# A change to a kernel

A Trainium2 kernel in Tile. Each change is traced through the code before it is run; then its result is given, and at the end why.

## The inputs

From the reference program:

~~~python
kernel_name = 'mk_decoder_postln_d1_seqx_r4_461b4e'
~~~

The reference program's inputs, by name, type and shape:

~~~text
x: float32 [8, 256, 256]
ctx_1024: float32 [8, 256, 256]
L0_attn_diff: float32 [4, 256, 256]
L0_attn_h_in_proj_w: float32 [1024, 256]
L0_attn_h_conv_w: float32 [512, 4]
L0_attn_h_conv_b: float32 [512]
L0_attn_h_x_proj_w: float32 [48, 512]
L0_attn_h_dt_proj_w: float32 [512, 16]
L0_attn_h_dt_proj_b: float32 [512]
L0_attn_h_A_log: float32 [512, 16]
L0_attn_h_D_param: float32 [512]
L0_attn_h_out_proj_w: float32 [256, 512]
L0_attn_d_in_proj_w: float32 [1024, 256]
L0_attn_d_conv_w: float32 [512, 4]
L0_attn_d_conv_b: float32 [512]
L0_attn_d_x_proj_w: float32 [48, 512]
L0_attn_d_dt_proj_w: float32 [512, 16]
L0_attn_d_dt_proj_b: float32 [512]
L0_attn_d_A_log: float32 [512, 16]
L0_attn_d_D_param: float32 [512]
L0_attn_d_out_proj_w: float32 [256, 512]
L0_xattn_Wq: float32 [256, 256]
L0_xattn_bq: float32 [256]
L0_xattn_Wk: float32 [256, 256]
L0_xattn_bk: float32 [256]
L0_xattn_Wv: float32 [256, 256]
L0_xattn_bv: float32 [256]
L0_xattn_Wo: float32 [256, 256]
L0_xattn_bo: float32 [256]
L0_xattn_W1: float32 [256, 1024]
L0_xattn_b1: float32 [1024]
L0_xattn_W2: float32 [1024, 256]
L0_xattn_b2: float32 [256]
L0_xattn_ln1_g: float32 [256]
L0_xattn_ln1_b: float32 [256]
L0_xattn_ln2_g: float32 [256]
L0_xattn_ln2_b: float32 [256]
L0_ffn_router_w: float32 [160, 256]
L0_ffn_expert_bias: float32 [160]
L0_ffn_w_gate: float32 [160, 128, 256]
L0_ffn_w_down: float32 [160, 256, 128]
L0_ffn_w_gate_shared: float32 [128, 256]
L0_ffn_w_down_shared: float32 [256, 128]
~~~

## The kernel

This version passes the check below. Parts that the changes do not touch are left out, as marked.

~~~python
from contextlib import ExitStack
import concourse.bass as bass
import concourse.tile as tile
from concourse import mybir
from concourse.bass_types import dram_disjoint_views
from concourse.masks import make_identity
from concourse._compat import with_exitstack
F32 = mybir.dt.float32
AF = mybir.ActivationFunctionType
ALU = mybir.AluOpType
AX = mybir.AxisListType
P = 128
B, S, D = 8, 256, 256
KD = D // P
TT = S // P
DI = 512
KI = DI // P
NS = 16
RK = 16
NTAP = 4
FF = 1024
KF = FF // P
NE = 160
TOPK = 8
ROUTED_SCALE = 2.5
EPS = 1e-5
NR = 4
NG = NS // NR
CH = P // NR
NC = DI // CH
NP = NC // 2
PAIRS = 4
LEAD = 3
NT = 512
T = B * S
NTT = T // P
FIRST_ROWS = 5
FIRST = 56
LANES = 8
MOST = -(-(T * TOPK // P + NE) // LANES) * LANES
FEW = 32
PER = P // FEW
SHARED = 18
USUAL = T * TOPK // P + 2 * LANES - FIRST
CAP = 1600
OVER = -(-(T * TOPK // P + T * TOPK // CAP) // LANES) * LANES
FILLS = 16
W = D + 2
BIG = 1 << 20
C_CONVW = 0
C_CONVB = C_CONVW + KI * NTAP
C_DTB = C_CONVB + KI
C_D = C_DTB + KI
C_ALOG = C_D + KI
C_BQ = C_ALOG + NC * NG
C_BK = C_BQ + KD
# ... lines 57 to 59 left out
C_BV = C_H1 + KD
C_END = C_BV + KD
R_BO, R_B2, R_G1, R_H1, R_G2, R_H2 = (i * D for i in range(6))
R_EB = 6 * D
R_END = R_EB + NE
@with_exitstack
def decoder_layer(
    ctx: ExitStack,
    tc: tile.TileContext,
    x: bass.AP,
# ... lines 70 to 85 left out
):
    nc = tc.nc
    PSUM = bass.MemoryType.PSUM
    I32 = mybir.dt.int32
    keep = ctx.enter_context(tc.tile_pool(name="keep", bufs=1))
    pools = {}
    small = ctx.enter_context(tc.tile_pool(name="small", bufs=4))
    dram = ctx.enter_context(tc.tile_pool(name="dram", bufs=1, space=bass.MemoryType.DRAM))
    ident = keep.tile([P, P], F32, name="ident")
    make_identity(nc, ident)
    eps = keep.tile([P, 1], F32, name="eps")
    nc.vector.memset(eps, EPS)
    x3_d = dram.tile([T, D], F32, name="x3_d")
    x3t_d = dram.tile([P, KD, B * S], F32, name="x3t_d")
    y_d = dram.tile([T * TOPK, D], F32, name="y_d")
    pairs_d = dram.tile([NE * CAP, W], F32, name="pairs_d")
    over_d = dram.tile([NE * (T - CAP), W], F32, name="over_d")
    info_d = dram.tile([P, NTT, TOPK, 2], F32, name="info_d")
    pair_views = dram_disjoint_views(pairs_d, NTT * TOPK + 1)
    over_views = dram_disjoint_views(over_d, NTT * TOPK)
    y_views = dram_disjoint_views(y_d, FIRST + MOST + OVER + SHARED)
    so_far = keep.tile([P, NE], F32, name="so_far")
    nc.gpsimd.iota(so_far, pattern=[[T // P, NE]], base=0, channel_multiplier=0, allow_small_or_imprecise_dtypes=True)
    tiny = keep.tile([P, 1], F32, name="tiny")
    nc.vector.memset(tiny, 1e-9 / ROUTED_SCALE)
    expert_no = keep.tile([P, NE], F32, name="expert_no")
    nc.gpsimd.iota(expert_no, pattern=[[1, NE]], base=0, channel_multiplier=0, allow_small_or_imprecise_dtypes=True)
    part_no = keep.tile([P, 1], F32, name="part_no")
    nc.gpsimd.iota(part_no, pattern=[[0, 1]], base=0, channel_multiplier=1, allow_small_or_imprecise_dtypes=True)
    few_no = keep.tile([P, 1], F32, name="few_no")
    for q in range(PER):
        nc.vector.tensor_scalar_add(few_no[q * FEW : (q + 1) * FEW], part_no[q * FEW : (q + 1) * FEW], float(-q * FEW))
    minus_one = keep.tile([P, 1], F32, name="minus_one")
    nc.vector.memset(minus_one, -1.0)
    turn = keep.tile([P, 2, -(-MOST // P)], I32, name="turn")
    nc.gpsimd.iota(turn, pattern=[[0, 2], [P, turn.shape[-1]]], base=0, channel_multiplier=1)
    nc.vector.tensor_single_scalar(turn[:, 0, :], turn[:, 0, :], LANES - 1, op=ALU.bitwise_and)
    nc.vector.tensor_single_scalar(turn[:, 1, :], turn[:, 1, :], LANES.bit_length() - 1, op=ALU.logical_shift_right)
    lane_step = keep.tile([P, 2, turn.shape[-1]], F32, name="lane_step")
    nc.vector.tensor_copy(lane_step, turn)
    ones = keep.tile([P, P], F32, name="ones")
    nc.vector.memset(ones, 1.0)
    before_me = keep.tile([P, P], F32, name="before_me")
    nc.gpsimd.affine_select(
        out=before_me, in_=ones, pattern=[[1, P]], compare_op=ALU.is_gt, fill=0.0, base=0, channel_multiplier=-1
    )
    def bank(name):
        return pools["ps"].tile([P, NT], F32, tag="ps", name=name)
    in_act = [""]
    def tables(name):
        if in_act[0] != name:
            nc.scalar.preload_act_table_set(name)
        in_act[0] = name
    def exps():
        tables("natural_log_exp_and_others")
    silus = "silu_and_others"
    def moments(src, name):
        n = src.shape[1]
        st = small.tile([P, n, 6], F32, tag="st", name=f"st_{name}")
        mv = small.tile([P, n, 2], F32, tag="mv", name=f"mv_{name}")
        for c in range(n):
            nc.vector.bn_stats(st[:, c, :], src[:, c, :])
        for c in range(n):
            nc.vector.bn_aggr(mv[:, c, :], st[:, c, :])
        return mv
    def normed(dst, src, mv, name):
        n = src.shape[1]
        rs = small.tile([P, n], F32, tag="rs", name=f"rs_{name}")
        nm = small.tile([P, n], F32, tag="nm", name=f"nm_{name}")
        nb = small.tile([P, n], F32, tag="nb", name=f"nb_{name}")
        exps()
        nc.scalar.activation(rs, mv[:, :, 1], AF.Ln, bias=eps)
        nc.scalar.activation(rs, rs, AF.Exp, scale=-0.5)
        nc.scalar.activation(nm, mv[:, :, 0], AF.Identity, scale=-1.0)
        for c in range(n):
            nc.scalar.activation(nb[:, c : c + 1], nm[:, c : c + 1], AF.Identity, scale=rs[:, c : c + 1])
        for c in range(n):
            nc.scalar.activation(
                dst[:, c, :], src[:, c, :], AF.Identity, bias=nb[:, c : c + 1], scale=rs[:, c : c + 1]
            )
    def layernorm(dst, src, name):
        normed(dst, src, moments(src, name), name)
    def turned(src, name):
        pt = bank(f"pt_{name}").rearrange("p (k t) -> p k t", k=KD)
        for k in range(KD):
            for c in range(TT):
                nc.tensor.transpose(pt[:, k, c * P : (c + 1) * P], src[:, c, k * P : (k + 1) * P], ident)
        return pt
    def mid(row, n):
        return row[:, None, :].to_broadcast([P, n, row.shape[-1]])
    lst = ctx.enter_context(tc.tile_pool(name="lst", bufs=1))
    with ExitStack() as first:
        wts = first.enter_context(tc.tile_pool(name="wts", bufs=1))
        scan = ctx.enter_context(ExitStack())
        m1 = scan.enter_context(tc.tile_pool(name="m1", bufs=1, side="right"))
        m2 = scan.enter_context(tc.tile_pool(name="m2", bufs=2, side="right"))
        m4 = scan.enter_context(tc.tile_pool(name="m4", bufs=PAIRS, side="right"))
        m5 = scan.enter_context(tc.tile_pool(name="m5", bufs=5, side="right"))
        pools["ps"] = first.enter_context(tc.tile_pool(name="ps_rest", bufs=2, space=PSUM))
        ps_head = scan.enter_context(tc.tile_pool(name="ps_head", bufs=1, space=PSUM, side="right"))
        held = scan.enter_context(tc.tile_pool(name="held", bufs=1, space=PSUM, side="right"))
        a1 = first.enter_context(tc.tile_pool(name="a1", bufs=1))
        a2 = first.enter_context(tc.tile_pool(name="a2", bufs=2))
        dr = first.enter_context(tc.tile_pool(name="dr", bufs=2, space=bass.MemoryType.DRAM))
        def weight(src, k, n, name):
            t = wts.tile([P, k, n], F32, name=name)
            nc.sync.dma_start(t, src.rearrange("(k p) n -> p k n", p=P))
            return t
        xt = wts.tile([P, KD, S], F32, name="xt")
        def load_x(b):
            nc.sync.dma_start(xt, x_t[:, b, :].rearrange("(k p) t -> p k t", p=P))
        cv = wts.tile([P, C_END], F32, name="cv")
        nc.sync.dma_start(cv, cols)
        load_x(0)
        in_x = weight(in_w[0], KD, DI, "in_x")
        in_z = weight(in_w[1], KD, DI, "in_z")
        xp_sb = weight(xp_w, KI, RK + 2 * NS, "xp_sb")
        dt_sb = wts.tile([RK, DI], F32, name="dt_sb")
        nc.sync.dma_start(dt_sb, dt_w)
        out_sb = weight(out_w, KI, D, "out_sb")
        rv = wts.tile([P, R_END], F32, name="rv")
        nc.sync.dma_start(rv, rows.partition_broadcast(P))
        wq, wk, wv, wo = (weight(attn_w[i], KD, D, f"attn_w{i}") for i in range(4))
        w1_sb = weight(w1, KD, FF, "w1_sb")
        w2_sb = weight(w2, KF, D, "w2_sb")
        rt_sb = weight(router, KD, NE, "rt_sb")
        no_pair = a1.tile([P, TOPK, W], F32, tag="rows8_1", name="no_pair")[:, 0, :]
        nc.vector.memset(no_pair, 0.0)
        nc.vector.memset(no_pair[:, D : D + 1].bitcast(I32), BIG)
        nc.scalar.dma_start(y_d[0:1, 0:1], no_pair[0:1, 0:1])
        def fill(i):
            n = NE // FILLS
            v = pairs_d.rearrange("(e p) w -> p e w", e=NE)[:P, i * n : (i + 1) * n, :]
            nc.scalar.dma_start(v, no_pair[:, None, :].to_broadcast([P, n, W]))
        na = wts.tile([P, NC * NG], F32, name="na")
        exps()
# ... lines 222 to 224 left out
        diag = wts.tile([P, KI, P], F32, name="diag")
        for k in range(KI):
            nc.vector.tensor_scalar_mul(diag[:, k, :], ident, cv[:, C_D + k : C_D + k + 1])
        over = wts.tile([P, CH], F32, name="over")
        nc.vector.tensor_add(over, ident[:, :CH], ident[:, CH : 2 * CH])
        for r in range(2, NR):
            nc.vector.tensor_add(over, over, ident[:, r * CH : (r + 1) * CH])
        decay = [held.tile([P, NG // 2, S], F32, name=f"decay{j}") for j in range(2)]
        for t in decay:
            nc.vector.memset(t[:, :, 0:1], 0.0)
        states = held.tile([P, NG, S], F32, name="states")
        states_f = states.rearrange("p g t -> p (g t)")
        ya = held.tile([P, 2, S], F32, name="ya")
        def head(b, made):
            t = made["t"] = {}
            def bank(name):
                return ps_head.tile([P, NT], F32, tag="ps_head", name=name)
# ... lines 242 to 284 left out
        def projected(bank, b, w, j, name):
            pj = bank(f"{name}_{b}_{j}").rearrange("p (e t) -> p e t", e=2)
            for e in range(2):
                o = (2 * j + e) * P
                for k in range(KD):
                    nc.tensor.matmul(pj[:, e, :], w[:, k, o : o + P], xt[:, k, :], start=(k == 0), stop=(k == KD - 1))
            return pj
        def tap_now(b, j, t):
            if j == 0:
                t["u"] = m2.tile([P, KI, S], F32, tag="u", name=f"u_{b}")
            for e in range(2):
                k = 2 * j + e
                nc.scalar.activation(
                    t["u"][:, k, :], t["pj", j][:, e, :], AF.Identity, bias=cv[:, C_CONVB + k : C_CONVB + k + 1],
                    scale=cv[:, C_CONVW + (k + 1) * NTAP - 1 : C_CONVW + (k + 1) * NTAP],
                )
        def taps_before(b, j, e, t):
            k, u = 2 * j + e, t["u"]
            for i in range(NTAP - 1):
                late = NTAP - 1 - i
                nc.vector.scalar_tensor_tensor(
                    u[:, k, late:], t["pj", j][:, e, : S - late],
                    cv[:, C_CONVW + k * NTAP + i : C_CONVW + k * NTAP + i + 1], u[:, k, late:], ALU.mult, ALU.add,
                )
        def gate_part(b, j, pz, t):
            if j == 0:
                t["sz"] = m2.tile([P, KI, S], F32, tag="sz", name=f"sz_{b}")
            nc.scalar.copy(t["sz"][:, 2 * j : 2 * j + 2, :], pz)
        def steps_b_c(bank, b, t):
            px = bank(f"px_{b}")
            for k in range(KI):
                nc.tensor.matmul(
                    px[: RK + 2 * NS, :S], xp_sb[:, k, :], t["u"][:, k, :], start=(k == 0), stop=(k == KI - 1)
                )
            return px
        def b_c(b, t, made):
            t["xd"] = m1.tile([RK + 2 * NS, S], F32, tag="xd", name=f"xd_{b}")
            nc.scalar.copy(t["xd"], t["px"][: RK + 2 * NS, :S])
            bc_d = dr.tile([2, NS, S], F32, tag="bc_d", name=f"bc_d_{b}")
            nc.sync.dma_start(bc_d.rearrange("a n t -> (a n) t"), t["xd"][RK:, :])
            made["bc"] = [m2.tile([P, NG, S], F32, tag=f"bc{a}", name=f"bc{a}_{b}") for a in range(2)]
            made["bc_d"] = bc_d
            for n in ("v", "e", "delta"):
                t[n] = m1.tile([P, KI, S], F32, tag=n, name=f"{n}_{b}")
            t["spread_d"] = dr.tile([2, DI, S], F32, tag="spread_d", name=f"spread_d_{b}")
        def wider(bank, b, j, t):
            pd = bank(f"pd_{b}_{j}").rearrange("p (e t) -> p e t", e=2)
            for i in range(2):
                k = 2 * j + i
                nc.tensor.matmul(pd[:, i, :], dt_sb[:, k * P : (k + 1) * P], t["xd"][:RK, :], start=True, stop=True)
            return pd
        def with_bias(b, k, pd, t):
            nc.scalar.activation(t["v"][:, k, :], pd, AF.Identity, bias=cv[:, C_DTB + k : C_DTB + k + 1])
        def exp_of(part, t):
            nc.scalar.activation(t["e"][:, part], t["e"][:, part], AF.Exp, scale=-1.0)
            nc.scalar.activation(t["delta"][:, part], t["e"][:, part], AF.Identity, bias=ones[:, 0:1])
        def rounding(part, t):
            e = t["e"][:, part]
            nc.vector.scalar_tensor_tensor(e, t["delta"][:, part], 1.0, e, ALU.subtract, ALU.subtract)
        def log_of(part, t):
            tables("natural_log")
            nc.scalar.activation(t["delta"][:, part], t["delta"][:, part], AF.Ln)
            exps()
        def step_sizes(part, t):
            delta = t["delta"][:, part]
            nc.vector.scalar_tensor_tensor(delta, t["v"][:, part], 0.0, delta, ALU.max, ALU.add)
        def spread_out(b, part, t, made, eng):
            eng.tensor_mul(t["v"][:, part], t["delta"][:, part], t["u"][:, part])
            for a, n in enumerate(("delta", "v")):
                d = t["spread_d"][a].rearrange("(k p) t -> p k t", p=P)
                nc.sync.dma_start(d[:, part], t[n][:, part])
            made.setdefault("spread", [])
            made.update(u=t["u"], spread_d=t["spread_d"], spread_to=part.stop)
            if "sz" in t:
                made["sz"] = t["sz"]
        def warm(n):
            for _ in range(n):
                nc.tensor.matmul(states[:, 0, :P], ident, ones, start=True, stop=True)
        def first_head(made):
            t = made["t"] = {}
# ... lines 365 to 392 left out
        def first_gate(made):
            t = made["t"]
            for j in range(KI // 2):
                yield 1 + 3 * j, 1
                pz = projected(bank, 0, in_z, j, "pz")
                yield 3 + 3 * j, 0
                gate_part(0, j, pz, t)
            load_x(1)
            tables(silus)
            nc.scalar.activation(t["sz"], t["sz"], AF.Silu)
            exps()
            made["sz"] = t["sz"]
        def rows_of(b, a, made):
            for r in range(NR):
                nc.sync.dma_start(
                    made["bc"][a][r * CH : (r + 1) * CH],
                    made["bc_d"][a].rearrange("(g r) t -> r g t", r=NR)[r].partition_broadcast(CH),
                )
        def spread(b, j, made):
            both = []
            for a, name in enumerate(("spread_delta", "spread_du")):
                t = m4.tile([P, 2, S], F32, tag=name, name=f"{name}_{b}_{j}")
                for r in range(NR):
                    nc.sync.dma_start(
                        t[r * CH : (r + 1) * CH],
                        made["spread_d"][a, 2 * j * CH : 2 * (j + 1) * CH, :].rearrange("(q i) t -> i q t", i=CH),
                    )
                both.append(t)
            made["spread"].append(both)
        def product(b, n, made):
            g = m4.tile([P, NG, S], F32, tag="g", name=f"g_{b}_{n}")
            nc.gpsimd.tensor_mul(g, made["bc"][0], mid(made["spread"][n // 2][1][:, n % 2, :], NG))
            made[n] = g.rearrange("p g t -> p (g t)")
        def decays(b, n, made, j):
            delta = made["spread"][n // 2][0]
            for e in range(NG // 2):
                g = j * (NG // 2) + e
                nc.scalar.activation(
                    decay[j][:, e, 1:], delta[:, n % 2, 1:], AF.Exp,
                    scale=na[:, n * NG + g : n * NG + g + 1],
                )
        def scans(b, n, made, j):
            part = slice(j * NT, (j + 1) * NT)
            nc.vector.tensor_tensor_scan(
                states_f[:, part], decay[j].rearrange("p g t -> p (g t)"), made[n][:, part], 0.0,
                ALU.mult, ALU.add,
            )
        def read_out(b, n, made):
            h = m5.tile([P, NG, S], F32, tag="h", name=f"h_{b}_{n}")
            nc.vector.tensor_mul(h, states, made["bc"][1])
            made["h", n] = h
        def summed(b, k, made):
            nc.tensor.matmul(
                ya[:, k % 2, :], diag[:, k, :], made["u"][:, k, :], start=True, stop=False, skip_group_check=True
            )
            hs = [made.pop(("h", k * NR + q)) for q in range(NR)]
            for g in range(NG):
                for q in range(NR):
                    nc.tensor.matmul(
                        ya[q * CH : (q + 1) * CH, k % 2, :], over, hs[q][:, g, :],
                        start=False, stop=(g == NG - 1), skip_group_check=True, tile_position=(0, q * CH),
                    )
        def gated(k, made):
            nc.vector.tensor_mul(made["sz"][:, k, :], made["sz"][:, k, :], ya[:, k % 2, :])
        def fetched(b):
            xn = a2.tile([P, TT, D], F32, tag="xn", name=f"xn_{b}")
            nc.sync.dma_start(xn, x[b].rearrange("(c p) d -> p c d", p=P))
            ct = a1.tile([P, KD, S], F32, tag="ct", name=f"ct_{b}")
            nc.sync.dma_start(ct, cx_t[:, b, :].rearrange("(k p) t -> p k t", p=P))
            cn = a2.tile([P, TT, D], F32, tag="cn", name=f"cn_{b}")
            nc.sync.dma_start(cn, cx[b].rearrange("(c p) d -> p c d", p=P))
            return xn, ct, cn
        def rest(b, sz, xn, ct, cn):
            def projected(w, src, name):
                pp = bank(f"p{name}_{b}").rearrange("p (m t) -> p m t", m=KD)
                for m in range(KD):
                    for k in range(KD):
                        nc.tensor.matmul(
                            pp[:, m, :], w[:, k, m * P : (m + 1) * P], src[:, k, :], start=(k == 0), stop=(k == KD - 1)
                        )
                return pp
            def biased(dst, pp, bias):
                for m in range(KD):
                    nc.scalar.activation(dst[:, m, :], pp[:, m, :], AF.Identity, bias=cv[:, bias + m : bias + m + 1])
                return dst
# ... lines 478 to 494 left out
            early = a1.tile([P, 4, KD, S], F32, tag="early", name=f"early_{b}")
# ... lines 496 to 512 left out
            x1t = a1.tile([P, KD, S], F32, tag="x1t", name=f"x1t_{b}")
# ... lines 514 to 530 left out
            top = small.tile([P, TT], F32, tag="top", name=f"top_{b}")
# ... lines 532 to 534 left out
            total = small.tile([P, TT], F32, tag="total", name=f"total_{b}")
# ... lines 536 to 556 left out
            at = a1.tile([P, KD, S], F32, tag="x1t", name=f"at_{b}")
# ... lines 558 to 576 left out
            x2t = a1.tile([P, KD, S], F32, tag="x2t", name=f"x2t_{b}")
# ... lines 578 to 585 left out
            ht = a1.tile([P, KF, S], F32, tag="ht", name=f"ht_{b}")
# ... lines 587 to 621 left out
            x3 = a1.tile([P, TT, D], F32, tag="x2t", name=f"x3_{b}")
            normed(x3, x2, mv, f"x3_{b}")
            nc.sync.dma_start(x3_d[b * S : (b + 1) * S, :].rearrange("(c p) d -> p c d", p=P), x3)
            rows8 = [a1.tile([P, TOPK, W], F32, tag=f"rows8_{c}", name=f"rows8_{b}_{c}") for c in range(TT)]
# ... lines 626 to 630 left out
            xt = a1.tile([P, KD, S], F32, tag="x3t", name=f"x3t_{b}")
# ... lines 632 to 642 left out
            pr = a1.tile([P, TT, NE], F32, tag="pr", name=f"pr_{b}")
# ... lines 644 to 647 left out
            chosen = a1.tile([P, TT, NE], F32, tag="chosen", name=f"chosen_{b}")
            best = small.tile([P, TT, TOPK], F32, tag="best", name=f"best_{b}")
            which = small.tile([P, TT, TOPK], mybir.dt.uint32, tag="which", name=f"which_{b}")
            whichf = small.tile([P, TT, TOPK], F32, tag="whichf", name=f"whichf_{b}")
            den = small.tile([P, TT], F32, tag="den", name=f"den_{b}")
# ... lines 653 to 677 left out
            info = small.tile([P, TT, TOPK, 2], F32, tag="info", name=f"info_{b}")
            place = small.tile([P, TT, TOPK], F32, tag="place", name=f"place_{b}")
            placei = small.tile([P, TT, TOPK], I32, tag="placei", name=f"placei_{b}")
            expert = a1.tile([P, TT, TOPK], I32, tag="expert", name=f"expert_{b}")
            late = a1.tile([P, TT, TOPK], F32, tag="late", name=f"late_{b}")
            for c in range(TT):
                at = pn[:, c * NE : (c + 1) * NE]
                key = a1.tile([P, NE], F32, tag="key", name=f"key_{b}_{c}")
# ... lines 686 to 696 left out
            for c in range(TT):
                yield 90 + c, 0
                match = a1.tile([P, TOPK, TOPK], F32, tag="match", name=f"match_{b}_{c}")
# ... lines 700 to 704 left out
                share = small.tile([P, TOPK], F32, tag="share", name=f"share_{b}_{c}")
# ... lines 706 to 710 left out
        def scatter(b, placei, rows8):
            for c in range(TT):
                for j in range(TOPK):
                    nc.gpsimd.indirect_dma_start(
                        out=pair_views[(b * TT + c) * TOPK + j],
                        out_offset=bass.IndirectOffsetOnAxis(ap=placei[:, c, j : j + 1], axis=0),
                        in_=rows8[c][:, j, :], in_offset=None, bounds_check=NE * CAP - 1, oob_is_err=False,
                    )
                    if j % 2:
                        yield
        def go(stages):
            while stages:
                try:
                    return next(stages[0])
                except StopIteration:
                    stages.pop(0)
        lists = {}
        def places(kinds):
            p = 0
            for kind in kinds:
                p += (2, 3, 1)[kind]
                yield p, kind
        def rooms(tmp, wide):
            used = {}
            def room(tag, n):
                if tag == "de":
                    return wide
                if tag not in used:
                    used[tag] = sum(w for _, w in used.values()), n
                assert used[tag][0] + n <= tmp.shape[1]
                return tmp[:, used[tag][0] : used[tag][0] + n]
            return room
        def counted(name, cnt):
            yield 1
            total = bank(f"total_{name}")[:, :NE]
            nc.tensor.matmul(total, ones, so_far, start=True, stop=True)
            yield 0
            nc.vector.scalar_tensor_tensor(cnt, expert_no, float(-T), total, ALU.mult, ALU.add)
        def whole_blocks(nblk, cnti):
            nc.vector.tensor_scalar_add(nblk, nblk, float(P - 1))
            nc.vector.tensor_copy(cnti, nblk)
            nc.vector.tensor_single_scalar(cnti, cnti, P.bit_length() - 1, op=ALU.logical_shift_right)
            nc.vector.tensor_copy(nblk, cnti)
        def added_up(ends, nblk):
            nc.vector.tensor_tensor_scan(ends, ones[:, 0:1].to_broadcast([P, NE]), nblk, 0.0, ALU.mult, ALU.add)
        def lane_of(name, kept, ends):
            leni = kept.tile([P, 1], I32, name=f"leni_{name}")
            length = kept.tile([P, 1], F32, name=f"len_{name}")
            nc.vector.tensor_scalar_add(length, ends[:, NE - 1 : NE], float(LANES - 1))
            nc.vector.tensor_copy(leni, length)
            nc.vector.tensor_single_scalar(leni, leni, LANES.bit_length() - 1, op=ALU.logical_shift_right)
            nc.vector.tensor_copy(length, leni)
            lists["len", name] = length, leni
        def listed(name, q, n, kept, room, ends, nblk, done=None, cnt=None, pitch=CAP):
            length = lists["len", name][0]
            step = lane_step[:, 1, q : q + 1]
            bn = kept.tile([P, 1], F32, name=f"bn_{name}_{q}")
            past = kept.tile([P, 1], F32, name=f"past_{name}_{q}")
# ... lines 769 to 771 left out
            val = kept.tile([P, 3], F32, name=f"val_{name}_{q}")
            of, start, again = (val[:, i : i + 1] for i in range(3))
            pre, at, end = (kept.tile([P, 1], F32, name=f"{x}_{name}_{q}") for x in ("pre", "at", "end"))
# ... lines 775 to 806 left out
            where = kept.tile([P, 2, n], I32, name=f"where_{name}_{q}")
            skip = kept.tile([P, n], I32, name=f"skip_{name}_{q}")
            of_row = kept.tile([P, n], F32, name=f"of_row_{name}_{q}") if n == P else room("of_row", n)
# ... lines 810 to 824 left out
        def listed_few(kept, room, ends, whole, cnt):
            n = SHARED * PER
            val = kept.tile([P, 3], F32, name="val_few")
            of, start, again = (val[:, i : i + 1] for i in range(3))
            at, end = (kept.tile([P, 1], F32, name=f"{x}_few") for x in ("at", "end"))
# ... lines 830 to 846 left out
            where = kept.tile([P, 2, n], I32, name="where_few")
            skip = kept.tile([P, SHARED], I32, name="skip_few")
# ... lines 849 to 853 left out
        def first_list():
            assert not scattered
            come = lst.tile([1, 2], F32, name="come")
            nc.sync.dma_start(come[:, 0:1], pairs_d[0:1, 0:1])
            room = rooms(
                *(m1.tile([P, KI, S], F32, tag=x, name=f"room_{x}").rearrange("p k t -> p (k t)") for x in "ve")
            )
            cnt, nblk, ends = (room(x, NE) for x in ("cnt", "nblk", "ends"))
            done = lists["done"] = lst.tile([P, NE], F32, name="done")
# ... lines 863 to 880 left out
        def other_list(kept):
            room = rooms(*(kept.tile([P, 3 * P], F32, name=f"room_b{i}") for i in range(2)))
            cnt, nblk, ends = (kept.tile([P, NE], F32, name=f"{x}_b") for x in ("cnt", "nblk", "ends"))
            left, whole, few, few_ends, some = (
                kept.tile([P, NE], F32, name=f"{x}_b") for x in ("left", "whole", "few", "few_ends", "some")
            )
            lefti = kept.tile([P, NE], I32, name="lefti_b")
            done, cnti = lists["done"], room("cnti", NE).bitcast(I32)
            over = lists["over"] = kept.tile([P, NE], F32, name="over")
            resti = lists["rest"] = kept.tile([P, 1], I32, name="resti")
            lists["b"] = kept, room, ends, nblk, done, cnt
            def kinds():
# ... lines 893 to 918 left out
                rest_of, most_over = (kept.tile([P, 1], F32, name=x) for x in ("rest_of", "most_over"))
# ... lines 920 to 926 left out
        def begin(stages):
            c = [now + 1, stages, None]
            chains.append(c)
            c[2] = next(stages)
        def go_on(places=1):
            nonlocal now
            for _ in range(places):
                now += 1
                while True:
                    due = [c for c in chains if c[0] + c[2][0] <= now]
                    if not due:
                        break
                    c = min(due, key=lambda c: c[2][1])
                    c[2] = next(c[1], None)
                    if c[2] is None:
                        chains.remove(c)
        E_ = mybir.EngineType
        with tc.manual_schedule(engines={E_.PE, E_.Activation, E_.DVE, E_.Pool}):
            starting = first_head(rows_made[0])
            next(starting)
            def with_values():
                pb = bank("pb")
                for k in range(KD):
                    bv = a1.tile([P, P], F32, tag="key", name=f"bv_{k}")
                    nc.vector.tensor_scalar_mul(bv, ones, cv[:, C_BV + k : C_BV + k + 1])
                    nc.tensor.matmul(pb[:, :D], bv, wo[:, k, :], start=(k == 0), stop=(k == KD - 1))
                nc.vector.tensor_add(rv[:, R_BO : R_BO + D], rv[:, R_BO : R_BO + D], pb[:, :D])
# ... lines 954 to 957 left out
            def load(upto):
                nonlocal loaded
                while loaded < min(upto, B * NP):
                    b, j = loaded // NP, loaded % NP
                    if 2 * (j + 1) > NR * rows_made[b].get("spread_to", 0):
                        break
                    if j == 0:
                        rows_of(b, 0, rows_made[b])
                    spread(b, j, rows_made[b])
                    if j == 0:
                        rows_of(b, 1, rows_made[b])
                    loaded += 1
# ... lines 970 to 1028 left out
            NX = LANES
            bw = ctx.enter_context(tc.tile_pool(name="bw", bufs=1, side="right"))
            bx = ctx.enter_context(tc.tile_pool(name="bx", bufs=3, side="right"))
            bo = ctx.enter_context(tc.tile_pool(name="bo", bufs=6, side="right"))
            bp = ctx.enter_context(tc.tile_pool(name="bp", bufs=2, space=PSUM, side="right"))
            NXX = NX + 2
            we = [bw.tile([P, KD * P + D], F32, name=f"we{i}") for i in range(NX)]
            xg = [bw.tile([P, W], F32, name=f"xg{i}") for i in range(NXX)]
# ... lines 1037 to 1039 left out
            tail = lists["tail"] = ctx.enter_context(tc.tile_pool(name="tail", bufs=1, side="right"))
            base = lists["base"] = tail.tile([P, NTT, D], F32, name="base")
            x3t = lists["x3t"] = tail.tile([P, KD, B * S], F32, name="x3t")
            def load_x3(rows):
                tiles = slice(rows.start * TT, rows.stop * TT)
                cols = slice(rows.start * S, rows.stop * S)
                nc.sync.dma_start(base[:, tiles], x3_d[cols, :].rearrange("(i p) d -> p i d", p=P))
                nc.sync.dma_start(x3t[:, :, cols], x3t_d[:, :, cols])
            sh = bw.tile([P, KD * P + D], F32, name="sh")
            nc.sync.dma_start(sh, shared)
            under = {}
            loads = {}
            def fetch(turn):
                kind, i = turn
                why = "a number past the last expert or place makes the DMA skip"
                def numbers(where, v, i, n, engine, most):
                    _, at = nc.values_load_multi_w_load_instructions(
                        where[0:1, v, i : i + n], engines=[engine], min_val=0, max_val=most,
                        skip_runtime_bounds_check_because=why,
                    )
                    if most >= NE:
                        return at
                    return [nc.s_assert_within(a, 0, most, skip_runtime_bounds_check_because=why) for a in at]
                def load_w(w, e):
                    src = experts[bass.ds(e, 1), :, :].rearrange("o p n -> p (o n)")
                    nc.sync.dma_start(w, src, bounds_check="skip_entire_dma")
                if kind == "few":
                    where, skip = lists["few"]
# ... lines 1068 to 1070 left out
                    x = shared_x[n % len(shared_x)]
                    at = numbers(where, 0, i * PER, PER, E_.SP, NE - 1)
                    for q in range(PER):
                        load_w(w[q], at[q])
                    at = numbers(where, 1, i * PER, PER, E_.Activation, NE * CAP - FEW)
                    for q in range(PER):
                        nc.scalar.dma_start(
# ... lines 1078 to 1085 left out
                w, x = we[n % NX], xg[n % NXX]
                src = {"a": pair_views[NTT * TOPK], "b": pairs_d, "c": over_d}[kind]
                if i % 2 == 0:
                    lists["at"] = (
                        numbers(where, 0, i, 2, E_.SP, NE - 1), numbers(where, 1, i, 2, E_.Activation, src.shape[0] - P)
                    )
                load_w(w, lists["at"][0][i % 2])
                nc.scalar.dma_start(x, src[bass.ds(lists["at"][1][i % 2], P), :], bounds_check="skip_entire_dma")
                under[turn] = dict(w=[w], x=x, skip=skip[:, i : i + 1])
            def turn_x(turn):
                t = under[turn]
                name = f"{turn[0]}_{turn[1]}"
                pt = bp.tile([P, NT], F32, tag="bt", name=f"bt_{name}")[:, : KD * P]
                for k in range(KD):
                    nc.tensor.transpose(pt[:, k * P : (k + 1) * P], t["x"][:, k * P : (k + 1) * P], ident)
                t["xt"] = bx.tile([P, KD * P], F32, tag="bx", name=f"bx_{name}")
                nc.vector.tensor_copy(t["xt"], pt)
                t["pair"] = bo.tile([P, 1], I32, tag="pair", name=f"pair_{name}")
                nc.vector.tensor_tensor(t["pair"], t["x"][:, D : D + 1].bitcast(I32), t["skip"], ALU.add)
            def inner(turn):
                t = under[turn]
                name = f"{turn[0]}_{turn[1]}"
                ph = bp.tile([P, NT], F32, tag="bh", name=f"bh_{name}")[:, :P]
                n = P // len(t["w"])
                for q, w in enumerate(t["w"]):
                    for k in range(KD):
                        nc.tensor.matmul(
                            ph[:, q * n : (q + 1) * n], w[:, k * P : (k + 1) * P],
                            t["xt"][:, k * P + q * n : k * P + (q + 1) * n], start=(k == 0), stop=(k == KD - 1),
                        )
                t["g"] = bx.tile([P, P], F32, tag="bg", name=f"bg_{name}")
                tables(silus)
                nc.scalar.activation(t["g"], ph, AF.Silu)
            def outer(turn, odd):
                t = under[turn]
                name = f"{turn[0]}_{turn[1]}"
                py = bp.tile([P, NT], F32, tag="by", name=f"by_{name}")[:, :D]
                if len(t["w"]) == 1:
                    nc.tensor.matmul(py, t["g"], t["w"][0][:, KD * P :], start=True, stop=True)
                else:
                    for q, w in enumerate(t["w"]):
                        part = slice(q * FEW, (q + 1) * FEW)
                        nc.tensor.matmul(
                            py[part], t["g"][:, part], w[:, KD * P :], start=True, stop=True, skip_group_check=True,
                            tile_position=(0, q * FEW),
                        )
                t["y"] = bo.tile([P, D], F32, tag="bo", name=f"bo_{name}")
# ... lines 1133 to 1137 left out
            def store(turn):
                t = under.pop(turn)
                nc.gpsimd.indirect_dma_start(
                    out=y_views[turn[1] + {"a": 0, "b": FIRST, "c": FIRST + MOST, "few": FIRST + MOST + OVER}[turn[0]]],
                    out_offset=bass.IndirectOffsetOnAxis(ap=t["pair"], axis=0),
                    in_=t["y"], in_offset=None, bounds_check=T * TOPK - 1, oob_is_err=False,
                )
            def go_through(turns, between):
                n = len(turns)
                fetched = 0
                for s in range(-2, n + 1):
                    while fetched < min(n, max(s, 0) + NX - 1):
                        fetch(turns[fetched])
                        fetched += 1
                    if 0 <= s + 2 < n:
                        turn_x(turns[s + 2])
                    if 0 <= s + 1 < n:
                        inner(turns[s + 1])
                    if 0 <= s < n:
                        outer(turns[s], s % 2)
                    if 0 <= s - 1 < n:
                        store(turns[s - 1])
                    between(s)
            def sums(b):
                if b % 2 == 0:
                    ph = bank(f"sh_{b}")
                    for k in range(KD):
                        nc.tensor.matmul(
                            ph, sh[:, k * P : (k + 1) * P], lists["x3t"][:, k, b * S : b * S + NT],
                            start=(k == 0), stop=(k == KD - 1),
                        )
                    yield
                    lists["hs"] = lists["tail"].tile([P, NT], F32, tag=f"hs{b // 2 % 2}", name=f"hs_{b}")
                    nc.scalar.activation(lists["hs"], ph, AF.Silu)
                    yield
                pn = bank(f"yn_{b}").rearrange("p (c d) -> p c d", c=TT)
                for c in range(TT):
                    i = (b % 2) * TT + c
                    nc.tensor.matmul(
                        pn[:, c, :], lists["hs"][:, i * P : (i + 1) * P], sh[:, KD * P :], start=True, stop=True
                    )
                yield
                part = lists["base"][:, b * TT : (b + 1) * TT, :]
                nc.vector.tensor_add(part, part, pn)
                yield
            def rest_of_chains():
                while now < routed:
                    go_on()
                    go(scattered)
                    yield
                begin(other_list(bw))
                while chains or scattered:
                    go_on()
                    go(scattered)
                    yield
            def rows_summed():
                for b in range(B):
                    yield from sums(b)
            beside = [rest_of_chains(), rows_summed()]
            LINKS, THEN, MANY = 4.4, 1.6, 14
            gone = 0
            def between(s):
# ... lines 1200 to 1202 left out
                if s < 0:
                    return
                if s < FIRST - NX:
                    while gone < LINKS * min(s + 1, MANY) + THEN * max(s + 1 - MANY, 0):
                        next(beside[0], None)
                        gone += 1
                elif s == FIRST - NX:
# ... lines 1210 to 1212 left out
                    pools["ps"] = ctx.enter_context(tc.tile_pool(name="ps", bufs=2, space=PSUM))
                    late = ctx.enter_context(tc.tile_pool(name="late", bufs=1))
                    shared_w.extend(late.tile([P, KD * P + D], F32, name=f"shared_w{i}") for i in range(3 * PER))
                    shared_x.extend(late.tile([P, W], F32, name=f"shared_x{i}") for i in range(3))
                    for t in shared_x:
                        nc.gpsimd.memset(t, 0.0)
                elif s == FIRST + LANES:
                    load_x3(slice(B - 2, B))
                elif s > FIRST:
                    next(beside[1], None)
            turns = [("a", i) for i in range(FIRST)]
            few = 0
            for i in range(USUAL):
                turns.append(("b", i))
                if few < SHARED and (i + 1) * SHARED >= (few + 1) * (USUAL - 4):
                    turns.append(("few", few))
                    few += 1
            go_through(turns, between)
    y8s = ctx.enter_context(tc.tile_pool(name="y8s", bufs=5))
    def summed_up():
        on, pn = {}, {}
        for i in range(NTT + 1):
            if i < NTT:
                y8 = y8s.tile([P, TOPK, D], F32, tag="y8", name=f"y8_{i}")
                nc.sync.dma_start(
                    y8, y_d[i * P * TOPK : (i + 1) * P * TOPK, :].rearrange("(p j) d -> p j d", j=TOPK)
                )
                half = TOPK // 2
                nc.vector.tensor_add(y8[:, :half, :], y8[:, :half, :], y8[:, half:, :])
                pn[i] = bank(f"on_{i}")[:, :D]
                for j in range(half):
                    nc.tensor.matmul(pn[i], ident, y8[:, j, :], start=(j == 0), stop=(j == half - 1))
            if i > 0:
                k = i - 1
                t = y8s.tile([P, 1, D], F32, tag="on", name=f"on_{k}")
                nc.vector.tensor_add(t[:, 0, :], pn.pop(k), lists["base"][:, k, :])
                normed(t, t, moments(t, f"on_{k}"), f"on_{k}")
                nc.scalar.dma_start(out.rearrange("b s d -> (b s) d")[k * P : (k + 1) * P, :], t[:, 0, :])
    with tc.manual_schedule(engines={E_.PE, E_.Activation, E_.DVE, E_.Pool}):
        summed_up()
    more = nc.values_load(lists["rest"][0:1, 0:1], min_val=1, max_val=MOST + T)
    in_act[0] = ""
    with tc.If(more > 1):
        with (
            tc.tile_pool(name="rest8", bufs=1) as rest8,
            tc.manual_schedule(engines={E_.PE, E_.Activation, E_.DVE, E_.Pool}),
        ):
            for q in range(-(-USUAL // P), -(-MOST // P)):
                for _ in listed("b", q, P, *lists["b"]):
                    pass
            go_through([("b", i) for i in range(USUAL, MOST)], lambda s: None)
            no_pair = rest8.tile([P, W], F32, name="no_pair_c")
            nc.vector.memset(no_pair, 0.0)
            nc.vector.memset(no_pair[:, D : D + 1].bitcast(I32), BIG)
            nc.sync.dma_start(
                over_d.rearrange("(e p) w -> p e w", e=NE)[:P], no_pair[:, None, :].to_broadcast([P, NE, W])
            )
            info = rest8.tile([P, NTT, TOPK, 2], F32, name="info_c")
            nc.sync.dma_start(info, info_d)
            for i in range(NTT):
                r8 = rest8.tile([P, TOPK, W], F32, tag="r8", name=f"r8_{i}")
                nc.sync.dma_start(r8[:, :, :D], x3_d[i * P : (i + 1) * P, None, :].to_broadcast([P, TOPK, D]))
                nc.gpsimd.iota(
                    r8[:, :, D : D + 1].bitcast(I32), pattern=[[1, TOPK], [0, 1]], base=i * P * TOPK,
                    channel_multiplier=TOPK,
                )
                nc.vector.tensor_copy(r8[:, :, D + 1], info[:, i, :, 1])
                placei, ei = (rest8.tile([P, TOPK], I32, tag=x, name=f"{x}_c{i}") for x in ("placei", "ei"))
                e, late = (rest8.tile([P, TOPK], F32, tag=x, name=f"{x}_c{i}") for x in ("e", "late"))
# ... lines 1282 to 1285 left out
                nc.vector.scalar_tensor_tensor(place, e, float(-T), place, ALU.mult, ALU.add)
                nc.vector.tensor_scalar_add(place, place, float(-CAP))
                nc.vector.tensor_scalar(late, place, 0.0, float(BIG), ALU.is_lt, ALU.mult)
                nc.vector.tensor_add(place, place, late)
                nc.vector.scalar_tensor_tensor(placei, e, float(T - CAP), place, ALU.mult, ALU.add)
                for j in range(TOPK):
                    nc.gpsimd.indirect_dma_start(
                        out=over_views[i * TOPK + j], out_offset=bass.IndirectOffsetOnAxis(ap=placei[:, j : j + 1], axis=0),
                        in_=r8[:, j, :], in_offset=None, bounds_check=NE * (T - CAP) - 1, oob_is_err=False,
                    )
            kept, room, ends, nblk = lists["b"][:4]
# ... lines 1297 to 1301 left out
            for q in range(-(-OVER // P)):
                for _ in listed("c", q, P, rest8, room, ends, nblk, cnt=over, pitch=T - CAP):
                    pass
            go_through([("c", i) for i in range(OVER)], lambda s: None)
            summed_up()
def laid_out(inputs):
    import numpy as np
    def get(name):
        return np.asarray(inputs[name])
    def columns(v, width=1):
        return v.reshape(-1, P, width).transpose(1, 0, 2).reshape(P, -1)
# ... lines 1313 to 1353 left out
def kernel(**inputs):
# ... lines 1355 to 1358 left out
    for name, a in laid_out(inputs).items():
        arrays[f"in_{name}_dram"] = a
        args.append(
            nc.dram_tensor(f"in_{name}_dram", a.shape, mybir.dt.from_np(a.dtype), kind="ExternalInput").ap()
        )
    args.append(nc.dram_tensor("out_0_dram", (B, S, D), F32, kind="ExternalOutput").ap())
    with tile.TileContext(nc) as tc:
        decoder_layer(tc, *args)
    r = run_bass_kernel_spmd(nc, [arrays], core_ids=[0])
    return r.results[0]["out_0_dram"]
~~~

## The check

Each version is built for the chip and then run in the instruction-level simulator with its race detector on. The run must end, and the outputs must be finite and agree with the reference within bounds. A version can fail by a data race, a semaphore race, a deadlock, NaN or inf, wrong values, a read of memory that it has not written, or a refusal by the build. The simulator fills memory that was never written with NaN and refuses most reads of bytes that still belong to an earlier tile. Tile gives a tile its slot at its first write; tiles of one tag take their slots in the order in which the code first writes them, while other ready work may be reordered; a deadlock over slots is found when the kernel is built.

## Change 1, to the kernel above

~~~diff
--- before.py
+++ after.py
@@ -40,9 +40,9 @@
 MOST = -(-(T * TOPK // P + NE) // LANES) * LANES
 FEW = 32
 PER = P // FEW
-SHARED = 18
-USUAL = T * TOPK // P + 2 * LANES - FIRST
-CAP = 1600
+SHARED = 6
+USUAL = 64
+CAP = 512
 OVER = -(-(T * TOPK // P + T * TOPK // CAP) // LANES) * LANES
 FILLS = 16
 W = D + 2
@@ -212,7 +212,7 @@
         no_pair = a1.tile([P, TOPK, W], F32, tag="rows8_1", name="no_pair")[:, 0, :]
         nc.vector.memset(no_pair, 0.0)
         nc.vector.memset(no_pair[:, D : D + 1].bitcast(I32), BIG)
-        nc.scalar.dma_start(y_d[0:1, 0:1], no_pair[0:1, 0:1])
+        nc.scalar.dma_start(y_d.rearrange("(a p) d -> p a d", p=P), no_pair[:, None, :D].to_broadcast([P, T * TOPK // P, D]))
         def fill(i):
             n = NE // FILLS
             v = pairs_d.rearrange("(e p) w -> p e w", e=NE)[:P, i * n : (i + 1) * n, :]
@@ -1228,28 +1228,27 @@
                     turns.append(("few", few))
                     few += 1
             go_through(turns, between)
-    y8s = ctx.enter_context(tc.tile_pool(name="y8s", bufs=5))
-    def summed_up():
-        on, pn = {}, {}
-        for i in range(NTT + 1):
-            if i < NTT:
-                y8 = y8s.tile([P, TOPK, D], F32, tag="y8", name=f"y8_{i}")
-                nc.sync.dma_start(
-                    y8, y_d[i * P * TOPK : (i + 1) * P * TOPK, :].rearrange("(p j) d -> p j d", j=TOPK)
-                )
-                half = TOPK // 2
-                nc.vector.tensor_add(y8[:, :half, :], y8[:, :half, :], y8[:, half:, :])
-                pn[i] = bank(f"on_{i}")[:, :D]
-                for j in range(half):
-                    nc.tensor.matmul(pn[i], ident, y8[:, j, :], start=(j == 0), stop=(j == half - 1))
-            if i > 0:
-                k = i - 1
-                t = y8s.tile([P, 1, D], F32, tag="on", name=f"on_{k}")
-                nc.vector.tensor_add(t[:, 0, :], pn.pop(k), lists["base"][:, k, :])
-                normed(t, t, moments(t, f"on_{k}"), f"on_{k}")
-                nc.scalar.dma_start(out.rearrange("b s d -> (b s) d")[k * P : (k + 1) * P, :], t[:, 0, :])
-    with tc.manual_schedule(engines={E_.PE, E_.Activation, E_.DVE, E_.Pool}):
-        summed_up()
+            y8s = ctx.enter_context(tc.tile_pool(name="y8s", bufs=5))
+            def summed_up():
+                on, pn = {}, {}
+                for i in range(NTT + 1):
+                    if i < NTT:
+                        y8 = y8s.tile([P, TOPK, D], F32, tag="y8", name=f"y8_{i}")
+                        nc.sync.dma_start(
+                            y8, y_d[i * P * TOPK : (i + 1) * P * TOPK, :].rearrange("(p j) d -> p j d", j=TOPK)
+                        )
+                        half = TOPK // 2
+                        nc.vector.tensor_add(y8[:, :half, :], y8[:, :half, :], y8[:, half:, :])
+                        pn[i] = bank(f"on_{i}")[:, :D]
+                        for j in range(half):
+                            nc.tensor.matmul(pn[i], ident, y8[:, j, :], start=(j == 0), stop=(j == half - 1))
+                    if i > 0:
+                        k = i - 1
+                        t = y8s.tile([P, 1, D], F32, tag="on", name=f"on_{k}")
+                        nc.vector.tensor_add(t[:, 0, :], pn.pop(k), lists["base"][:, k, :])
+                        normed(t, t, moments(t, f"on_{k}"), f"on_{k}")
+                        nc.scalar.dma_start(out.rearrange("b s d -> (b s) d")[k * P : (k + 1) * P, :], t[:, 0, :])
+            summed_up()
     more = nc.values_load(lists["rest"][0:1, 0:1], min_val=1, max_val=MOST + T)
     in_act[0] = ""
     with tc.If(more > 1):
~~~

### Trace

1. The diff, in order.
 - Constants: `SHARED` 18→6, `USUAL` 88→64, `CAP` 1600→512. They size `pairs_d`, `over_d`, `OVER`, `y_views`, the `few` list and the turn list.
 - The one-element write of `y_d` becomes a write of the whole of `y_d` from `no_pair`, on the Activation queue.
 - Pool `y8s` and `summed_up` move under the first `manual_schedule` and inside `with ExitStack() as first`. The second `manual_schedule` around the first call disappears.

2. Derived sizes. `T * TOPK // P` = 128. `MOST` = 288 stays. `OVER` = roundup8(128 + 16384//512 = 160) = 160, before 144. `y_views` has 56+288+160+6 = 510 views. The highest index in use is `few`: 5+56+288+160 = 509, so it fits. The `c` turns reach 159+344 = 503, below the start of `few` at 504.

3. DRAM shapes. `pairs_d` is [81920, 258] and `over_d` is [160*1536 = 245760, 258]. Their sum is still NE*T rows. `fill` takes `"(e p) w -> p e w"` with p = 512 and slices `[:P]`, which is legal; the fill of `over_d` has p = 1536, also sliced to 128. Largest place: 245760 + BIG, about 1.3 million, below 2^24, so fp32 holds it exactly; the Trainium skill's VectorE page gives that limit for integers.

4. The new `y_d` write. The destination `"(a p) d -> p a d"` is [128, 128, 256]. The source `no_pair[:, None, :D].to_broadcast([P, 128, D])` has the same shape. `no_pair[:, :D]` is zero by `nc.vector.memset(no_pair, 0.0)`; the BIG word sits in column 256, outside `:D`. The partition is in dim 0 of the SBUF side and the step-0 repeat is in the source, while each destination element is named once. The runs number 16384 of 1 KiB, about 1024 per DMA engine, far under the 65,535 limit of the Trainium skill's DMA page. Both sides are F32, so there is no cast on this queue.

5. Can this write land after a scatter into `y_d` and erase it? The stores go through `y_views`, views of the same DRAM tile. Independently of how views are tracked, `no_pair` lives in tag `rows8_1` of `a1` with bufs=1. The next tile of that tag, `rows8_0_1`, can take its bytes only when the DMA that reads `no_pair` has completed. Rows of `rows8` go by `scatter` to `pairs_d`, `come` reads `pairs_d`, and only then are the lists made that the `a` turns and their stores use. The full write is therefore finished before the first store. That chain closes it.

6. Is the first `summed_up` reading unwritten rows? With 56+64 = 120 whole blocks and 24 `few` places, 160 experts will very likely leave pairs for the `If`. Those rows of `y_d` now hold zeros, so the first pass gives finite numbers. The later `summed_up()` in the `If` reads `y_d` again and rewrites `out`; `lists["base"]` is only read there (`t` is a separate tile), so repeating it is harmless.

7. Turn list. The `few` condition is `(i + 1) * 6 >= (few + 1) * 60`, met at i+1 = 10, 20, ..., 60, so six are placed. In total 56+64+6 = 126 turns and s runs -2..126. Fetch reaches turn 56 (first `b`) at s = 49, after `between(48)`, as with the old constants. The first `few` is turn 65 or 66, fetched near s = 59, after `late` gave `shared_w` at s = 48.

8. Is `rows_summed` finished? `sums` yields 4 times for an even b and 2 for an odd one: 24. `between` calls it for s = 57..126 except 64: 69 calls. The last `base` addition is done with room to spare. `load_x3` for b = 6, 7 comes at s = 64, after 7 steps; b = 6 begins at step 19. That order holds.

9. Lanes and the tail. `we[n % NX]` is reused when a block of the same expert follows on its lane. `n` is set in lines left out; FIRST = 56 and USUAL = 64 are both multiples of LANES = 8, so i = 64 continues the lanes, and 64 is even, so `lists["at"]` is set on the first trip of the `If`. `range(-(-USUAL // P), ...)` is range(1, 3) for 64 as for 88. The `c` lists take range(2) for 160, and were 2 for 144.

10. Moved code: scope and space. `summed_up`, `y8s` and `E_` remain names of `decoder_layer`, so the call in the `If` finds them. Is `first` still holding `wts` and `ps_rest`? Its close would be in lines left out of `between`. The printed sizes show that it must be done there: bp has tags bt, bh, by with bufs=2, 6 banks; `ps_rest` 2 makes 8; `ps` with 2 more fits only if `ps_rest` is gone. Then `y8s` (5*8 KiB + 5*1 KiB = 45 KiB) opens after `late`, exactly where it stood before, with the same pools live.

11. Order within the merged block. Trip i=0 takes bank `on_0`, i=1 takes `on_1` and then reads `on_0`, i=2 takes the slot of `on_0`, already read. The last trip, 16, only drains `on_15`. Two `ps` slots suffice in code order. The y8 load of sync waits for stores on `y_d`, all of which precede it in the code, and none of them needs a later instruction. No cycle arises. The previous users of `ps`, those of `sums`, have all been read by step 8.

12. What CAP = 512 changes in values. The first list sees 5*256 = 1280 tokens, which could not exceed 1600 but can exceed 512 for one expert. Whether the count is limited there is in left-out lines of `first_list` and `listed`. The mean at that point is 10240/160 = 64 pairs per expert and 102 at the end, so 512 needs a strong skew. `placei` beyond CAP, and the split of `few` past 24 places, are also in lines left out; the printed names use `SHARED * PER` and `CAP` symbolically.

13. The `If` body as now run. The fill of `over_d` precedes the `over_views` scatters in code, the stores use distinct views, and skipped DMAs leave older finite data whose pair number is pushed out of range by `skip`, so `bounds_check=T * TOPK - 1` drops them. Nothing printed is unordered.

14. Weighing. No certain fault appears. The riskiest new access is the whole-`y_d` write against the later stores; the bufs=1 tag `rows8_1` closes it. What remains open is the `If` path and the hidden list code under smaller limits. The forecast is a pass, with wrong values as the likeliest alternative.

Verdict before the run: it passes the check (chance of passing: 73 in 100).

### Result

The version passed the check.

## Why change 1 passed

A near version produced NaN or inf:

~~~text
NonfiniteError: y_d_72 has 23552 nan elements, 8.984375%
~~~

From that version to this one (the hunks that bear on the fault; one other is left out):

~~~diff
--- before.py
+++ after.py
@@ -213,5 +213,5 @@
         nc.vector.memset(no_pair, 0.0)
         nc.vector.memset(no_pair[:, D : D + 1].bitcast(I32), BIG)
-        nc.scalar.dma_start(y_d[0:1, 0:1], no_pair[0:1, 0:1])
+        nc.scalar.dma_start(y_d.rearrange("(a p) d -> p a d", p=P), no_pair[:, None, :D].to_broadcast([P, T * TOPK // P, D]))
         def fill(i):
             n = NE // FILLS
~~~

The risk is the first `summed_up()`, which loads every row of `y_d` before `tc.If(more > 1)` runs the leftover blocks. `USUAL = 64` and `SHARED = 6` allow 56 + 64 = 120 whole blocks and 6*4 = 24 `few` places, against 56 + 88 = 144 and 18*4 = 72 before. Pairs left for the `If` have no row yet when the first pass reads.

The widened `nc.scalar.dma_start(y_d.rearrange(...), no_pair[:, None, :D]...)` gives those rows zeros. The `If` then stores the rest, and its own `summed_up()` rewrites `out`.

Ahead of the stores, the near version wrote only `y_d[0:1, 0:1]`. Its message counts 23552 NaN elements at 8.984375%, so 262144 elements were examined: 1024 x 256, the size of one y8 load. 23552/256 = 92 rows, likely pairs stored only later. The message names `y_d_72`, not the reading instruction, so the y8 load is likely. One other hunk is left out; if it is the moved `summed_up`, moving that writes no row.

Before the change the larger limits likely reached every row in time, so the one-element write sufficed. The deciding rule, from the check as stated and the message: never-written memory is NaN. That the zeros precede the stores rests on the code: tag `rows8_1` has one buffer, and the lists follow the read of `pairs_d` into `come`, in lines partly left out.

On a chip. No chip run of this version is shown, and a pass in the simulator leaves that open.

The trace in hindsight. The forecast was right. Step 6 decided it, and step 5 closed the order of the new write against the stores. Step 7 is false once and loose once, harmlessly. "Fetch reaches turn 56 (first `b`) at s = 49": the loop fetches up to index s + 6, so s = 50. "The first `few` is turn 65 or 66, fetched near s = 59": block i = 9 is turn 65, the `few` is 66, fetched at s = 60. Both still follow `between(48)`.

Steps 5, 9, 10 and 12 lean on left-out lines: what waits for `come`, `n`, the close of `first`, and the lists under `CAP`. The pass settles the last two for these inputs in the simulator. The near run's 92 unwritten rows support step 6's leftover pairs.

To carry over. When a change lowers how many blocks run before a full read of a scatter target, check that every row not yet scattered has been initialised, and that the initialising write ends before the first scatter.
